# A change to a kernel

A Trainium2 kernel in raw Bass. Each change is traced through the code before it is run; then its result is given, and at the end why.

## The inputs

From the reference program:

~~~python
kernel_name = 'mk_flamingo_gated_d1_seqx_r8_d6c229'
~~~

The reference program's inputs, by name, type and shape:

~~~text
x: float32 [4, 256, 256]
ctx_2048: float32 [4, 256, 256]
g_xattn: float32 [1]
g_ffn: float32 [1]
L0_ffn_gate_w: float32 [8, 256]
L0_ffn_shared_gate_w: float32 [1, 256]
L0_ffn_wg: float32 [8, 176, 256]
L0_ffn_wu: float32 [8, 176, 256]
L0_ffn_wd: float32 [8, 256, 176]
L0_ffn_swg: float32 [704, 256]
L0_ffn_swu: float32 [704, 256]
L0_ffn_swd: float32 [256, 704]
~~~

## The kernel

This version passes the check below. Parts that the changes do not touch are left out, as marked.

~~~python
# ... lines 1 to 4 stand in the diff
B, S, D = 4, 256, 256
T = B * S
TILES = T // P
HALVES = 2
HT = TILES // HALVES
HN = HT * P
HB = B // HALVES
BT = S // P
KC = D // P
E, TOP = 8, 4
EI, SI = 176, 704
ROWS = E * EI + SI
FULL = ROWS // P
LAST = ROWS - FULL * P
UNITS = FULL + 1
MOE = E * EI // P
assert E * EI % P == 0
SHORT = UNITS - MOE - 1
# ... lines 23 to 29 stand in the diff
WC = GU + D
GUL = KC * P
LN_EPS = 1e-5
FP8_MAX, ACT_EPS, W_EPS = 448.0, 1e-4, 1e-6
EXP_BITS = 0x7F800000
SUBNORMAL = 2.0 ** -6
MAGIC = 1.5 * 2.0 ** 20
# ... lines 37 to 41 left out
def flamingo_gated_block(nc, xs, ctx_t, g_x, g_f, gate_t, w_full, w_last, out_t):
    rows_dram = nc.dram_tensor("rows_dram", (HALVES, G, HN), F32).ap()
    with ExitStack() as stack:
        def sb(name, shape, dt=F32):
            return stack.enter_context(nc.sbuf_tensor(name, shape, dt))
# ... lines 47 to 58 left out
        x1t = sb("x1t", [P, KC, T])
        h_hi = sb("h_hi", [P, KC, T], F32R)
        h_lo = sb("h_lo", [P, KC, T], F32R)
# ... lines 62 to 78 left out
        safe_c = sb("safe_c", [P, HALVES, CB])
        scl_c = sb("scl_c", [P, HALVES, CB])
        deq = sb("deq", [P, TILES, KC, 2])
# ... lines 82 to 93 stand in the diff
        earlier = sb("earlier", [P, E, E])
        rank = sb("rank", [P, HT, E])
        wsum = sb("wsum", [P, HT, 2])
        comb = sb("comb", [P, HT, G])
        comb_rows = sb("comb_rows", [G, HN])
        mix_b = sb("mix_b", [P, MOE, HN])
        sg_b = sb("sg_b", [P, HN])
        w_raw = sb("w_raw", [P, RING, WC])
        w_hi = sb("w_hi", [P, 2, WC], F32R)
        w_lo = sb("w_lo", [P, 2, WC], F32R)
        silu = sb("silu", [P, 2, HN])
        a_hi = sb("a_hi", [P, 2, HN], F32R)
        a_lo = sb("a_lo", [P, 2, HN], F32R)
# ... lines 107 to 112 stand in the diff
        OUT = bank[3:5]
        P0, P1, P2 = bank[5:8]
        BLK = (P0, P0)
        QT = (GATE, OUT[0], P1, P1)
        ATT = ((UP[0], UP[1]), (P1, P2), (P0, P2), (P0, P2))
        X1T = (OUT[1], P0, P1, P0)
        Y2T = (OUT[0], P1, P1, P2)
        LOGIT = (P0, P1)
        LOGIT_T = (P2, P0)
        COMBT = (P1, P2)
# ... lines 123 to 126 left out
        w_landed = [sem(f"w_landed{i}") for i in range(RING)]
# ... lines 128 to 132 left out
        tanh_done, gate_hi_done, gate_split = sem("tanh_done"), sem("gate_hi_done"), sem("gate_split")
# ... lines 134 to 139 left out
        logits_ready, logits_copied, logits_t = sem("logits_ready"), sem("logits_copied"), sem("logits_t")
        lg_ready, ex_in_ready, ex_ready = sem("lg_ready"), sem("ex_in_ready"), sem("ex_ready")
# ... lines 142 to 144 left out
        xq_ready, xqt_psum, xqt_ready = sem("xq_ready"), sem("xqt_psum"), sem("xqt_ready")
        att_ready, res0_ready = sem("att_ready"), sem("res0_ready")
        x1_ready, y2_ready = sem("x1_ready"), sem("y2_ready")
        var1_ready, rstd1_ready = sem("var1_ready"), sem("rstd1_ready")
        x1t_psum, x1t_copied = sem("x1t_psum"), sem("x1t_copied")
        y2t_psum, h_hi_done, h_lo_done = sem("y2t_psum"), sem("h_hi_done"), sem("h_lo_done")
# ... lines 151 to 154 left out
        a_hi_done, a_lo_done = sem("a_hi_done"), sem("a_lo_done")
        out_done, out_read, fin_done = sem("out_done"), sem("out_read"), sem("fin_done")
# ... lines 157 to 170 left out
        def _(sp):
            def load_x(b):
                sp.dma_start(x[:, tile_slice(b), :], xs[:, tile_slice(b), :]).then_inc(x_landed[b], 16)
            def load_w(n):
                c, slot = ORDER[n % UNITS], n % RING
                if n >= RING:
                    sp.wait_ge(d_lo_done, n - RING + 1)
                    sp.wait_ge(gu_lo_done, n - RING + 1)
                if c < FULL:
                    sp.dma_start(w_raw[:, slot, :], w_full[c]).then_inc(w_landed[slot], 16)
                else:
                    sp.dma_start(w_raw[:, slot, 0:GUL + D], w_last).then_inc(w_landed[slot], 16)
            def spread_rows(h):
# ... lines 184 to 186 left out
                if h == 1:
                    sp.wait_ge(out_read, 2)
                sp.dma_start(sg_b[:], rows_dram[h, E:G, :].to_broadcast((P, HN))).then_inc(sg_landed, 16)
# ... lines 190 to 198 left out
            sp.dma_start(gate_raw[:, :, 0:GP], gate_t).then_inc(gate_w_landed, 16)
            sp.dma_start(g_raw[:, 0:1], g_x.to_broadcast((P, 1))).then_inc(gates_landed, 16)
            sp.dma_start(g_raw[:, 1:2], g_f.to_broadcast((P, 1))).then_inc(gates_landed, 16)
            load_w(0)
            load_w(1)
            load_x(2)
# ... lines 205 to 220 stand in the diff
                sp.dma_start(out_t[k, :, HN:T], fin[:, k, :]).then_inc(stored, 16)
            sp.wait_ge(stored, 16 * HALVES * KC)
        @block.gpsimd
        def _(pool):
            nc.gpsimd.memzero(gate_raw[:]).then_inc(gate_zeroed, 1)
            nc.gpsimd.memset(eye[:], 0.0).then_inc(ident_filled, 1)
# ... lines 227 to 229 left out
            nc.gpsimd.affine_select(out=eye[:], in_=eye[:], compare_op=ALU.not_equal, fill=1.0, base=0,
                                    pattern=[[-1, P]], channel_multiplier=1).then_inc(ident_filled, 1)
            nc.gpsimd.memset(earlier[:], 0.0).then_inc(ident_filled, 1)
# ... lines 233 to 238 stand in the diff
                nc.gpsimd.tensor_tensor(root[:, b], ve[:, b], halves[:], ALU.pow).then_inc(root_ready, 1)
            def inverse_std1(b):
                pool.wait_ge(var1_ready, b + 1)
                nc.gpsimd.tensor_tensor(rstd1[:, tile_slice(b)], ve1[:, tile_slice(b)], halves[:, 0, :], ALU.pow)\
                    .then_inc(rstd1_ready, 1)
            def add_magic(b):
                pool.wait_ge(ctx_magic, b - HB + 1)
                val = cw[:, b].rearrange("p k n c -> p (k n c)")
                nc.gpsimd.tensor_tensor(val, val, ce[:, b].rearrange("p k n c -> p (k n c)"), ALU.add).then_inc(pool_did, 1)
            def subtract_magic(b):
                pool.wait_ge(pool_did, b - HB + 1)
                nc.gpsimd.tensor_tensor(cq[:, b].rearrange("p k c -> p (k c)"), cw[:, b].rearrange("p k n c -> p (k n c)"),
                                        ce[:, b].rearrange("p k n c -> p (k n c)"), ALU.subtract).then_inc(cq_ready[b], 1)
            def low_gu(n):
                cols = GUL if n % UNITS == SHORT else GU
                pool.wait_ge(gu_hi_done, n + 1)
                nc.gpsimd.tensor_tensor(w_lo[:, n % 2, 0:cols], w_raw[:, n % RING, 0:cols],
                                        w_hi[:, n % 2, 0:cols].bitcast(F32), ALU.subtract).then_inc(gu_lo_done, 1)
            def low_d(n):
                rows, at = (LAST, GUL) if n % UNITS == SHORT else (P, GU)
# ... lines 259 to 293 stand in the diff
        def _(a):
# ... lines 295 to 301 stand in the diff
                    last = nc.scalar.activation(xc[:, j].rearrange("p k c -> p (k c)"), x[:, j, :], ACT.Identity,
                                                bias=neg_mean[:, j:j + 1])
                last.then_inc(centred, 1)
            def scale_ctx(b):
                h, per = b // HB, 2 * KC
                a.wait_ge(ctx_scales, h + 1)
                for i in range(per):
                    at = (b % HB) * per + i
                    last = nc.scalar.activation(cw[:, b, i // 2, i % 2, :], cw[:, b, i // 2, i % 2, :], ACT.Copy,
                                                scale=scl_c[:, h, at:at + 1])
                last.then_inc(ctx_scaled, 1)
            def scale_x(b):
                a.wait_ge(mul_x_ready, b + 1)
                for j in tiles(b):
                    for k in range(KC):
                        last = nc.scalar.activation(xc[:, j, k, :], xc[:, j, k, :], ACT.Copy, scale=mul_x[:, j, k:k + 1])
                last.then_inc(x_scaled, 1)
            def copy_xqt(b):
                a.wait_ge(xqt_psum, b + 1)
                nc.scalar.activation(xqt[:, b], qt_view(b), ACT.Copy).then_inc(xqt_ready, 1)
            def residual0(b):
                a.wait_ge(att_ready, b + 1)
                a.wait_ge(deq_ready, b // HB + 1)
                for jj, j in enumerate(tiles(b)):
                    for n in range(2):
                        last = nc.scalar.activation(y2[:, j, n * P:(n + 1) * P], ATT[b][0][:, jj * D + n * P:jj * D + (n + 1) * P],
                                                    ACT.Copy, scale=deq[:, j, 0, n:n + 1])
                last.then_inc(res0_ready, 1)
            def copy_x1t(b):
                a.wait_ge(x1t_psum, b + 1)
                nc.scalar.activation(x1t[:, :, b * S:(b + 1) * S], X1T[b][:].rearrange("p (k t) -> p k t", k=KC), ACT.Copy)\
                    .then_inc(x1t_copied, 1)
            def high_h(b):
                a.wait_ge(y2t_psum, b + 1)
                nc.scalar.activation(h_hi[:, :, b * S:(b + 1) * S], Y2T[b][:].rearrange("p (k t) -> p k t", k=KC), ACT.Copy)\
# ... lines 337 to 349 stand in the diff
                    a.wait_ge(rows_stored, 16)
                nc.scalar.activation(comb_rows[:], COMBT[h][0:G, :], ACT.Copy).then_inc(rows_ready, 1)
            def high_gu(n):
                cols = GUL if n % UNITS == SHORT else GU
                a.wait_ge(w_landed[n % RING], 16 * (n // RING + 1))
                if n >= 2:
                    if (n - 2) % UNITS == SHORT:
                        a.wait_ge(gate_done, n - 1)
                    else:
# ... lines 359 to 366 stand in the diff
                a.wait_ge(gate_done, n + 1)
                if i < SHORT:
                    nc.scalar.activation(silu[:, n % 2, :], GATE[:], ACT.Silu).then_inc(silu_done, 1)
                elif i == SHORT:
                    nc.scalar.activation(silu[0:LAST, n % 2, :], GATE[0:LAST, :], ACT.Silu).then_inc(silu_done, 1)
                else:
                    nc.scalar.activation(GATE[:], GATE[:], ACT.Silu).then_inc(silu_done, 1)
            def high_a(n):
                rows = LAST if n % UNITS == SHORT else P
                a.wait_ge(act_done, n + 1)
                nc.scalar.activation(a_hi[0:rows, n % 2, :], UP[n % 2][0:rows, :], ACT.Copy).then_inc(a_hi_done, 1)
            def front(n):
                if n + 1 < 2 * UNITS:
                    high_gu(n + 1)
            def middle(n):
                silu_unit(n)
                high_d(n)
            def unit(n):
                front(n)
                middle(n)
                high_a(n)
# ... lines 388 to 391 left out
            nc.scalar.activation(g_tanh[:], g_raw[:], ACT.Tanh).then_inc(tanh_done, 1)
            scale_ctx(0)
            scale_x(1)
            scale_ctx(1)
# ... lines 396 to 485 stand in the diff
            steps = [0]
            def did(ins):
                steps[0] += 1
                ins.then_inc(dve_did, 1)
                return steps[0]
            def after(step):
                v.wait_ge(dve_did, step)
# ... lines 493 to 498 left out
            def moments(which, src, b):
                for j in tiles(b):
                    last = nc.vector.bn_stats(bn[:, which, j, :], src[:, j, :])
                after(did(last))
                for j in tiles(b):
                    last = nc.vector.bn_aggr(mv[:, which, j, :], bn[:, which, j, :])
# ... lines 505 to 517 left out
            def scales_ctx(h):
# ... lines 519 to 521 left out
                nc.vector.tensor_scalar(scl_c[:, h, :], scl_c[:, h, :], FP8_MAX, None, ALU.mult).then_inc(ctx_scales, 1)
# ... lines 523 to 543 left out
            def max_x(b):
                v.wait_ge(centred, b + 1)
                return did(nc.vector.tensor_reduce(amax_x[:, tile_slice(b), :], xc[:, tile_slice(b)],
                                                   op=ALU.max, axis=AX.X, apply_absolute_value=True))
# ... lines 548 to 555 left out
            def exponents_x(b):
                v.wait_ge(x_scaled, b + 1)
                flat = "p j k c -> p (j k c)"
                return did(exponents(xe[:, tile_slice(b)].rearrange(flat), xc[:, tile_slice(b)].rearrange(flat)))
            def magic_x(b, exponents_step):
                after(exponents_step)
                mag = xe[:, tile_slice(b)].rearrange("p j k c -> p (j k c)")
                return did(nc.vector.tensor_scalar(mag, mag, SUBNORMAL, MAGIC, ALU.max, ALU.mult))
            def round_x(b, magic_step):
                flat = "p j k c -> p (j k c)"
                val, mag = xc[:, tile_slice(b)].rearrange(flat), xe[:, tile_slice(b)].rearrange(flat)
                after(magic_step)
                after(did(nc.vector.tensor_tensor(val, val, mag, ALU.add)))
                nc.vector.tensor_tensor(xq[:, tile_slice(b)].rearrange(flat), val, mag, ALU.subtract).then_inc(xq_ready, 1)
            def dequant_scales(h):
# ... lines 571 to 583 left out
                last.then_inc(deq_ready, 1)
            def residual1(b):
                v.wait_ge(att_ready, b + 1)
                v.wait_ge(deq_ready, b // HB + 1)
                for jj, j in enumerate(tiles(b)):
                    for n in range(2):
                        ns = slice(n * P, (n + 1) * P)
                        last = nc.vector.scalar_tensor_tensor(x1[:, j, ns], ATT[b][1][:, jj * D + n * P:jj * D + (n + 1) * P],
# ... lines 592 to 598 left out
            def stats_x1(b):
                v.wait_ge(x1_ready, b + 1)
                moments(1, x1, b)
                nc.vector.tensor_scalar(ve1[:, tile_slice(b)], mv[:, 1, tile_slice(b), 1], LN_EPS, None, ALU.add)\
                    .then_inc(var1_ready, 1)
            def norm_x1(b):
                v.wait_ge(rstd1_ready, b + 1)
                for j in tiles(b):
                    last = nc.vector.tensor_scalar(y2[:, j, :], x1[:, j, :], mv[:, 1, j, 0:1], rstd1[:, j:j + 1],
                                                   ALU.subtract, ALU.mult)
                last.then_inc(y2_ready, 1)
            def low_h(b):
                ts = slice(b * S, (b + 1) * S)
# ... lines 612 to 621 stand in the diff
                v.wait_ge(lg_ready, h + 1)
                l = lg[:, :, 0:E]
                li = l.unsqueeze(3).to_broadcast((P, HT, E, E))
                lj = l.unsqueeze(2).to_broadcast((P, HT, E, E))
                maxed = did(nc.vector.tensor_reduce(lmax[:], l, op=ALU.max, axis=AX.X))
                equal = did(nc.vector.tensor_tensor(eq[:], lj, li, ALU.is_equal))
                after(maxed)
                nc.vector.tensor_tensor(ex_in[:, :, 0:E], l, lmax[:].unsqueeze(2).to_broadcast((P, HT, E)), ALU.subtract)
                nc.vector.tensor_scalar(ex_in[:, :, E:G], lg[:, :, E:G], -1.0, None, ALU.mult).then_inc(ex_in_ready, 1)
                nc.vector.tensor_tensor(gt[:], lj, li, ALU.is_gt)
                return equal
            def route_rank(equal):
                after(equal)
                after(did(nc.vector.tensor_tensor(eq[:], eq[:], earlier[:].unsqueeze(1).to_broadcast((P, HT, E, E)), ALU.mult)))
                after(did(nc.vector.tensor_tensor(gt[:], gt[:], eq[:], ALU.add)))
                return did(nc.vector.tensor_reduce(rank[:], gt[:], op=ALU.add, axis=AX.X))
            def route_weigh(h, ranked):
                after(ranked)
                v.wait_ge(ex_ready, h + 1)
# ... lines 641 to 648 left out
                nc.vector.tensor_copy(comb[:, :, E:G], wsum[:, :, 1:2]).then_inc(comb_done, 1)
            def mixed(n):
                c = ORDER[n % UNITS]
                v.wait_ge(silu_done, n + 1)
                v.wait_ge(mix_landed[c], 16 * len(SEGMENTS[c]) * (n // UNITS + 1))
                nc.vector.tensor_tensor(silu[:, n % 2, :], GATE[:], mix_b[:, c, :], ALU.mult).then_inc(mixed_done, 1)
            def gated(n):
                i = n % UNITS
                if i > SHORT:
                    v.wait_ge(mixed_done, mixes(n))
                else:
                    v.wait_ge(silu_done, n + 1)
                if i == SHORT:
                    if n >= 2:
                        v.wait_ge(a_lo_done, n - 1)
                    nc.vector.tensor_tensor(UP[n % 2][0:LAST, :], silu[0:LAST, n % 2, :], GATE[LAST:2 * LAST, :], ALU.mult)\
                        .then_inc(act_done, 1)
                else:
# ... lines 667 to 676 stand in the diff
                gated(n)
# ... lines 678 to 697 stand in the diff
            stats_x(0)
            max_ctx(0)
            scales_x(0, max_x(0))
# ... lines 701 to 712 left out
            round_x(1, mag_x1)
            exp_c1 = exponents_ctx(1)
            dequant_scales(0)
            mag_c1 = magic_ctx(1, exp_c1)
            round_ctx(1, mag_c1)
            residual_sum(0, residual1(0))
# ... lines 719 to 777 stand in the diff
            residual_sum(2, part_2)
            low_a(12)
            stats_x1(2)
            acts(13)
            norm_x1(2)
            low_a(13)
            part_3 = residual1(3)
            acts(14)
            residual_sum(3, part_3)
            low_a(14)
            stats_x1(3)
            acts(15)
# ... lines 790 to 818 stand in the diff
                pe.wait_ge(ctx_amax, HB * (h + 1))
                if h == 0:
                    pe.wait_ge(consts, 1)
                else:
                    pe.wait_ge(logits_copied, 1)
                nc.tensor.transpose(BLK[h][0:CB, 0:P], amax_c[:, h, :], eye[:]).then_inc(ctx_amax_t, 1)
# ... lines 825 to 828 left out
            def transpose_xq(b):
                pe.wait_ge(xq_ready, b + 1)
                if b == 2:
                    pe.wait_ge(rows_ready, 1)
                if b == 3:
                    pe.wait_ge(xqt_ready, 3)
                view = qt_view(b)
                for jj, j in enumerate(tiles(b)):
                    for k in range(KC):
                        last = nc.tensor.transpose(view[:, k, jj * P:(jj + 1) * P], xq[:, j, k, :], eye_b[:])
                last.then_inc(xqt_psum, 1)
            def attend(b):
# ... lines 841 to 847 left out
                for k in range(KC):
                    for jj in range(BT):
                        last = nc.tensor.matmul(ATT[b][k][:, jj * D:(jj + 1) * D], xqt[:, b, k, jj * P:(jj + 1) * P],
                                                cq[:, b, k, :], start=True, stop=True)
                last.then_inc(att_ready, 1)
            def transpose_tokens(b, src, dst, done):
                for k in range(KC):
                    for jj, j in enumerate(tiles(b)):
                        last = nc.tensor.transpose(dst[b][:, k * S + jj * P:k * S + (jj + 1) * P], src[:, j, k * P:(k + 1) * P], eye[:])
                last.then_inc(done, 1)
            def transpose_x1(b):
                pe.wait_ge(x1_ready, b + 1)
                if b == 2:
                    pe.wait_ge(xqt_ready, 4)
                transpose_tokens(b, x1, X1T, x1t_psum)
            def transpose_y2(b):
                pe.wait_ge(y2_ready, b + 1)
# ... lines 865 to 867 left out
            def three_passes(out, w, x_of, start, stop):
                blocks = len(w)
                for k in range(blocks):
                    for i, (a, b) in enumerate(((0, 0), (0, 1), (1, 0))):
                        last = nc.tensor.matmul(out, w[k][a], x_of[k][b], start=(start and k == 0 and i == 0),
                                                stop=(stop and k == blocks - 1 and i == 2))
                return last
            def tokens(h):
                ts = slice(h * HN, (h + 1) * HN)
# ... lines 877 to 894 stand in the diff
                for jj in range(HT):
                    last = nc.tensor.transpose(COMBT[h][0:G, jj * P:(jj + 1) * P], comb[:, jj, :], eye[:])
                last.then_inc(comb_psum, 1)
            def w_gu(n, which):
                at = which * KC * P
                return [(w_hi[:, n % 2, at + k * P:at + (k + 1) * P], w_lo[:, n % 2, at + k * P:at + (k + 1) * P])
                        for k in range(KC)]
            def keep_clock_up(count):
                for _ in range(count):
                    nc.tensor.matmul(GATE[:], eye_b[:], xqt[:, 0].rearrange("p k t -> p (k t)"), start=True, stop=True)
            def gate(n):
                h, i = n // UNITS, n % UNITS
                pe.wait_ge(gu_lo_done, n + 1)
                if i == 0:
                    pe.wait_ge(h_lo_done, HB * (h + 1))
# ... lines 910 to 917 left out
                three_passes(GATE[:], w_gu(n, 0), tokens(h), True, True).then_inc(gate_done, 1)
            def up(n):
                if n % UNITS == SHORT:
                    return
                if n >= 2:
                    pe.wait_ge(a_lo_done, n - 1)
# ... lines 924 to 942 stand in the diff
                gate(n)
                up(n)
                down(n - 1)
            ctx_block_max(0)
            ctx_spread_max(0)
            transpose_xq(0)
            attend(0)
            transpose_xq(1)
# ... lines 951 to 975 stand in the diff
            ctx_spread_max(1)
            up(6)
            down(5)
            unit(7)
            unit(8)
            gate(9)
# ... lines 982 to 997 stand in the diff
            transpose_y2(2)
            up(14)
            down(13)
            gate(15)
            transpose_x1(3)
            up(15)
            down(14)
            gate(16)
# ... lines 1006 to 1026 stand in the diff
    import numpy as np
    import concourse.bacc as bacc
    from concourse.bass_utils import run_bass_kernel_spmd
    a = {k: np.asarray(v) for k, v in inputs.items()}
    xs = np.ascontiguousarray(a["x"].reshape(TILES, P, D).transpose(1, 0, 2))
    ctx_t = np.ascontiguousarray(a["ctx_2048"].reshape(B, D, KC, P).transpose(3, 0, 2, 1))
    gate = np.concatenate([a["L0_ffn_gate_w"], a["L0_ffn_shared_gate_w"], np.zeros((GP - G, D), np.float32)])
    gate_t = np.ascontiguousarray(gate.reshape(GP, KC, P).transpose(2, 1, 0))
    gw = np.concatenate([a["L0_ffn_wg"].reshape(E * EI, D), a["L0_ffn_swg"]])
    uw = np.concatenate([a["L0_ffn_wu"].reshape(E * EI, D), a["L0_ffn_swu"]])
    dw = np.concatenate([a["L0_ffn_wd"].transpose(0, 2, 1).reshape(E * EI, D), a["L0_ffn_swd"].T])
    def cols(w, chunks, rows):
        return w.reshape(chunks, rows, KC, P).transpose(0, 3, 2, 1).reshape(chunks, P, KC * rows)
# ... lines 1040 to 1046 stand in the diff
              "w_full": w_full, "w_last": w_last}
    nc = bacc.Bacc("TRN2", target_bir_lowering=False, num_devices=1)
    args = [nc.dram_tensor(n, v.shape, mybir.dt.from_np(v.dtype), kind="ExternalInput").ap() for n, v in arrays.items()]
    out_t = nc.dram_tensor("out_t", (KC, P, T), F32, kind="ExternalOutput").ap()
# ... lines 1051 to 1054 left out
~~~

## The check

Each version is built for the chip and then run in the instruction-level simulator with its race detector on. The run must end, and the outputs must be finite and agree with the reference within bounds. A version can fail by a data race, a semaphore race, a deadlock, NaN or inf, wrong values, a read of memory that it has not written, or a refusal by the build. The simulator fills memory that was never written with NaN and refuses most reads of bytes that still belong to an earlier tile.

## Change 1, to the kernel above

~~~diff
--- before.py
+++ after.py
@@ -1,4 +1,5 @@
 from contextlib import ExitStack
+from math import e as EULER
 import concourse.bass as bass
 from concourse import mybir
 P = 128
@@ -23,7 +24,7 @@
 ORDER = [*range(MOE, UNITS), *range(MOE)]
 SEGMENTS = [[(e, max(e * EI - c * P, 0), min((e + 1) * EI - c * P, P)) for e in range(E)
              if e * EI < (c + 1) * P and (e + 1) * EI > c * P] for c in range(MOE)]
-RING = 6
+RING = 12
 G = E + 1
 GP = G + 1
 GU = 2 * KC * P
@@ -82,12 +83,12 @@
         g_raw = sb("g_raw", [P, 2])
         g_tanh = sb("g_tanh", [P, 2])
         gate_raw = sb("gate_raw", [P, KC, P])
-        gate_hi = sb("gate_hi", [P, KC, P], F32R)
-        gate_lo = sb("gate_lo", [P, KC, P], F32R)
-        lg_rows = sb("lg_rows", [GP, HN])
+        gate_hl = sb("gate_hl", [P, KC, P], F32R)
+        lg_rows = sb("lg_rows", [2 * GP, HN])
         lg = sb("lg", [P, HT, GP])
         lmax = sb("lmax", [P, HT])
         ex_in = sb("ex_in", [P, HT, G])
+        euler = sb("euler", [P, HT, G])
         ex = sb("ex", [P, HT, G])
         gt = sb("gt", [P, HT, E, E])
         eq = sb("eq", [P, HT, E, E])
@@ -107,6 +108,7 @@
         fin = sb("fin", [P, 2, HN])
         eye = sb("eye", [P, P])
         eye_b = sb("eye_b", [P, P], BF16)
+        fold = sb("fold", [2 * GP, GP])
         bank = [stack.enter_context(nc.psum_tensor(f"bank{i}", [P, HN], F32)) for i in range(8)]
         GATE = bank[0]
         UP = bank[1:3]
@@ -205,16 +207,17 @@
             load_x(3)
             for b in (2, 3):
                 sp.dma_start(cw[:, b], ctx_t[:, b]).then_inc(ctx_landed[b], 16)
-            for n in range(2, 9):
+            for n in range(2, RING):
                 load_w(n)
             spread_rows(0)
-            for n in range(9, 26):
+            for n in range(RING, RING + UNITS + 1):
                 load_w(n)
             for k in range(KC):
                 sp.wait_ge(fin_done, k + 1)
                 sp.dma_start(out_t[k, :, 0:HN], fin[:, k, :]).then_inc(stored, 16)
+            load_w(RING + UNITS + 1)
             spread_rows(1)
-            for n in range(26, 2 * UNITS):
+            for n in range(RING + UNITS + 2, 2 * UNITS):
                 load_w(n)
             for k in range(KC):
                 sp.wait_ge(fin_done, KC + k + 1)
@@ -233,6 +236,8 @@
             pool.wait_ge(ident_filled, 3)
             nc.gpsimd.affine_select(out=earlier[:], in_=earlier[:], compare_op=ALU.is_ge, fill=1.0, base=0,
                                     pattern=[[-1, E], [1, E]], channel_multiplier=0)
+            nc.gpsimd.tensor_tensor(fold[:], eye[0:2 * GP, 0:GP], eye[0:2 * GP, GP:2 * GP], ALU.add)
+            nc.gpsimd.memset(euler[:], EULER)
             nc.gpsimd.tensor_copy(eye_b[:], eye[:]).then_inc(consts, 1)
             def roots(b):
                 pool.wait_ge(var_ready, b + 1)
@@ -259,35 +264,56 @@
                 pool.wait_ge(d_hi_done, n + 1)
                 nc.gpsimd.tensor_tensor(w_lo[0:rows, n % 2, GU:WC], w_raw[0:rows, n % RING, at:at + D],
                                         w_hi[0:rows, n % 2, GU:WC].bitcast(F32), ALU.subtract).then_inc(d_lo_done, 1)
+            def low_gate_w():
+                pool.wait_ge(gate_hi_done, 1)
+                nc.gpsimd.tensor_tensor(gate_hl[:, :, GP:2 * GP], gate_raw[:, :, 0:GP], gate_hl[:, :, 0:GP].bitcast(F32),
+                                        ALU.subtract).then_inc(gate_split, 1)
+            def exp_router(h):
+                pool.wait_ge(ex_in_ready, h + 1)
+                nc.gpsimd.tensor_tensor(ex[:], euler[:], ex_in[:], ALU.pow).then_inc(ex_ready, 1)
             def weights(n):
                 low_gu(n + 1)
                 low_d(n)
             roots(0)
             roots(1)
+            pool.wait_ge(xq_ready, 2)
+            low_gate_w()
             low_gu(0)
             inverse_std1(0)
             inverse_std1(1)
+            pool.wait_ge(y2_ready, 2)
             weights(0)
+            exp_router(0)
             weights(1)
+            weights(2)
+            low_gu(4)
             roots(2)
-            weights(2)
-            weights(3)
+            low_d(3)
+            weights(4)
             roots(3)
-            for n in range(4, 8):
+            for n in range(5, 10):
                 weights(n)
             add_magic(2)
-            weights(8)
+            weights(10)
             subtract_magic(2)
-            weights(9)
+            weights(11)
             add_magic(3)
-            weights(10)
+            weights(12)
             subtract_magic(3)
-            weights(11)
+            low_gu(14)
             inverse_std1(2)
-            weights(12)
-            weights(13)
+            low_d(13)
+            weights(14)
+            low_gu(16)
             inverse_std1(3)
-            for n in range(14, 2 * UNITS - 1):
+            low_d(15)
+            weights(16)
+            weights(17)
+            weights(18)
+            low_gu(20)
+            exp_router(1)
+            low_d(19)
+            for n in range(20, 2 * UNITS - 1):
                 weights(n)
             low_d(2 * UNITS - 1)
         @block.scalar
@@ -295,7 +321,7 @@
             a.dma_start(x[:, 1:BT, :], xs[:, 1:BT, :]).then_inc(x_landed[0], 16)
             for b in range(HB):
                 a.dma_start(cw[:, b], ctx_t[:, b]).then_inc(ctx_landed[b], 16)
-            a.preload_act_table(ACT.Exp)
+            a.preload_act_table(ACT.Silu)
             def centre(b):
                 a.wait_ge(var_ready, b + 1)
                 for j in tiles(b):
@@ -337,13 +363,10 @@
                     .then_inc(h_hi_done, 1)
             def high_gate_w():
                 a.wait_ge(gate_w_landed, 16)
-                nc.scalar.activation(gate_hi[:], gate_raw[:], ACT.Copy).then_inc(gate_hi_done, 1)
+                nc.scalar.activation(gate_hl[:], gate_raw[:], ACT.Copy).then_inc(gate_hi_done, 1)
             def copy_logits(h):
                 a.wait_ge(logits_ready, h + 1)
-                nc.scalar.activation(lg_rows[:], LOGIT[h][0:GP, :], ACT.Copy).then_inc(logits_copied, 1)
-            def exp_router(h):
-                a.wait_ge(ex_in_ready, h + 1)
-                nc.scalar.activation(ex[:], ex_in[:], ACT.Exp).then_inc(ex_ready, 1)
+                nc.scalar.activation(lg_rows[:], LOGIT[h][0:2 * GP, :], ACT.Copy).then_inc(logits_copied, 1)
             def copy_comb(h):
                 a.wait_ge(comb_psum, h + 1)
                 if h == 1:
@@ -359,8 +382,8 @@
                         a.wait_ge(up_done, ups(n - 2))
                 nc.scalar.activation(w_hi[:, n % 2, 0:cols], w_raw[:, n % RING, 0:cols], ACT.Copy).then_inc(gu_hi_done, 1)
             def high_d(n):
-                rows, at = (LAST, GUL) if n % UNITS == SHORT else (P, GU)
-                nc.scalar.activation(w_hi[0:rows, n % 2, GU:WC], w_raw[0:rows, n % RING, at:at + D], ACT.Copy)\
+                at = GUL if n % UNITS == SHORT else GU
+                nc.scalar.activation(w_hi[:, n % 2, GU:WC], w_raw[:, n % RING, at:at + D], ACT.Copy)\
                     .then_inc(d_hi_done, 1)
             def silu_unit(n):
                 i = n % UNITS
@@ -396,90 +419,87 @@
             copy_xqt(0)
             high_gate_w()
             high_gu(0)
+            high_d(0)
+            high_gu(1)
             copy_xqt(1)
             residual0(0)
             residual0(1)
             copy_x1t(0)
+            copy_x1t(1)
             high_h(0)
-            copy_x1t(1)
             high_h(1)
-            unit(0)
-            front(1)
             copy_logits(0)
-            middle(1)
-            high_a(1)
-            front(2)
-            exp_router(0)
-            middle(2)
+            silu_unit(0)
+            high_a(0)
+            unit(1)
+            unit(2)
+            front(3)
+            copy_comb(0)
+            middle(3)
             centre(2)
-            high_a(2)
-            front(3)
-            middle(3)
             high_a(3)
             front(4)
+            middle(4)
             centre(3)
-            middle(4)
             high_a(4)
             front(5)
-            copy_comb(0)
             middle(5)
             scale_x(2)
             high_a(5)
             front(6)
             middle(6)
-            scale_ctx(2)
+            scale_x(3)
             high_a(6)
             front(7)
             middle(7)
-            scale_x(3)
+            scale_ctx(2)
             high_a(7)
             front(8)
             middle(8)
             scale_ctx(3)
             high_a(8)
             front(9)
+            middle(9)
             copy_xqt(2)
-            middle(9)
             high_a(9)
-            unit(10)
+            front(10)
+            middle(10)
+            copy_xqt(3)
+            high_a(10)
             front(11)
-            copy_xqt(3)
             middle(11)
             residual0(2)
             high_a(11)
             unit(12)
             front(13)
+            middle(13)
             copy_x1t(2)
-            middle(13)
             residual0(3)
             high_a(13)
             front(14)
+            middle(14)
             high_h(2)
-            middle(14)
             high_a(14)
             front(15)
+            middle(15)
             copy_x1t(3)
-            middle(15)
             high_a(15)
             front(16)
+            silu_unit(16)
             high_h(3)
-            middle(16)
+            high_d(16)
             high_a(16)
-            unit(17)
-            front(18)
+            front(17)
             copy_logits(1)
-            middle(18)
-            high_a(18)
-            front(19)
-            exp_router(1)
-            middle(19)
-            high_a(19)
-            unit(20)
-            front(21)
+            middle(17)
+            high_a(17)
+            unit(18)
+            unit(19)
+            front(20)
+            middle(20)
             copy_comb(1)
-            middle(21)
-            high_a(21)
-            for n in range(22, 2 * UNITS):
+            high_a(20)
+            for n in range(21, 2 * UNITS):
                 unit(n)
         @block.vector
         def _(v):
@@ -612,10 +632,6 @@
                 v.wait_ge(h_hi_done, b + 1)
                 nc.vector.tensor_tensor(h_lo[:, :, ts], Y2T[b][:].rearrange("p (k t) -> p k t", k=KC),
                                         h_hi[:, :, ts].bitcast(F32), ALU.subtract).then_inc(h_lo_done, 1)
-            def split_gate_w():
-                v.wait_ge(gate_hi_done, 1)
-                nc.vector.tensor_tensor(gate_lo[:], gate_raw[:], gate_hi[:].bitcast(F32), ALU.subtract)\
-                    .then_inc(gate_split, 1)
             def route_compare(h):
                 v.wait_ge(logits_t, h + 1)
                 nc.vector.tensor_copy(lg[:], LOGIT_T[h][:, 0:HT * GP].rearrange("p (j g) -> p j g", j=HT)).then_inc(lg_ready, 1)
@@ -667,10 +683,13 @@
                     v.wait_ge(up_done, ups(n))
                     nc.vector.tensor_tensor(UP[n % 2][:], silu[:, n % 2, :], UP[n % 2][:], ALU.mult).then_inc(act_done, 1)
             def low_a(n):
-                rows = LAST if n % UNITS == SHORT else P
                 v.wait_ge(a_hi_done, n + 1)
-                nc.vector.tensor_tensor(a_lo[0:rows, n % 2, :], UP[n % 2][0:rows, :], a_hi[0:rows, n % 2, :].bitcast(F32),
-                                        ALU.subtract).then_inc(a_lo_done, 1)
+                if n % UNITS == SHORT:
+                    nc.vector.tensor_tensor(a_hi[LAST:2 * LAST, n % 2, :], UP[n % 2][0:LAST, :],
+                                            a_hi[0:LAST, n % 2, :].bitcast(F32), ALU.subtract).then_inc(a_lo_done, 1)
+                else:
+                    nc.vector.tensor_tensor(a_lo[:, n % 2, :], UP[n % 2][:], a_hi[:, n % 2, :].bitcast(F32),
+                                            ALU.subtract).then_inc(a_lo_done, 1)
             def acts(n):
                 if n % UNITS > SHORT:
                     mixed(n)
@@ -678,20 +697,20 @@
             def unit(n):
                 acts(n)
                 low_a(n)
-            def add_shared(h):
+            def weigh_shared(h):
                 v.wait_ge(sg_landed, 16 * (h + 1))
                 if h == 1:
                     v.wait_ge(stored, 16 * KC)
                 for k in range(KC):
                     v.wait_ge(out_done, 2 * KC * h + k + 1)
                     nc.vector.tensor_tensor(fin[:, k, :], OUT[k][:], sg_b[:], ALU.mult).then_inc(out_read, 1)
+            def add_shared(h, k):
+                v.wait_ge(out_read, KC * h + k + 1)
+                xt = x1t[:, k, h * HN:(h + 1) * HN]
+                return did(nc.vector.scalar_tensor_tensor(xt, fin[:, k, :], g_tanh[:, 1:2], xt, ALU.mult, ALU.add))
+            def finish(h, added):
                 for k in range(KC):
-                    v.wait_ge(out_read, KC * h + k + 1)
-                    xt = x1t[:, k, h * HN:(h + 1) * HN]
-                    did(nc.vector.scalar_tensor_tensor(xt, fin[:, k, :], g_tanh[:, 1:2], xt, ALU.mult, ALU.add))
-            def finish(h, step):
-                after(step)
-                for k in range(KC):
+                    after(added[k])
                     v.wait_ge(out_done, 2 * KC * h + KC + k + 1)
                     nc.vector.scalar_tensor_tensor(fin[:, k, :], OUT[k][:], g_tanh[:, 1:2], x1t[:, k, h * HN:(h + 1) * HN],
                                                    ALU.mult, ALU.add).then_inc(fin_done, 1)
@@ -719,59 +738,60 @@
             part_1 = residual1(1)
             stats_x1(0)
             residual_sum(1, part_1)
+            stats_x1(1)
             norm_x1(0)
-            stats_x1(1)
-            split_gate_w()
             norm_x1(1)
             low_h(0)
             low_h(1)
-            unit(0)
+            equal_0 = route_compare(0)
+            acts(0)
+            low_a(0)
+            ranked_0 = route_rank(equal_0)
             acts(1)
+            route_weigh(0, ranked_0)
+            low_a(1)
+            acts(2)
+            low_a(2)
             stats_x(2)
-            low_a(1)
-            equal_0 = route_compare(0)
-            acts(2)
             max_ctx(2)
-            low_a(2)
-            ranked_0 = route_rank(equal_0)
             acts(3)
-            max_x_2 = max_x(2)
             low_a(3)
-            route_weigh(0, ranked_0)
             stats_x(3)
             acts(4)
+            low_a(4)
+            max_x_2 = max_x(2)
             max_ctx(3)
-            low_a(4)
             scales_x(2, max_x_2)
+            acts(5)
+            low_a(5)
             max_x_3 = max_x(3)
-            acts(5)
             block_max_ctx(1)
-            low_a(5)
             scales_x(3, max_x_3)
+            acts(6)
+            weigh_shared(0)
+            low_a(6)
             scales_ctx(1)
-            acts(6)
+            acts(7)
             exp_x2 = exponents_x(2)
-            add_shared(0)
-            low_a(6)
             mag_x2 = magic_x(2, exp_x2)
-            acts(7)
+            low_a(7)
+            exp_x3 = exponents_x(3)
+            mag_x3 = magic_x(3, exp_x3)
+            acts(8)
+            round_x(2, mag_x2)
+            low_a(8)
             exp_c2 = exponents_ctx(2)
-            low_a(7)
             magic_ctx(2, exp_c2)
-            round_x(2, mag_x2)
-            acts(8)
-            exp_x3 = exponents_x(3)
-            low_a(8)
-            mag_x3 = magic_x(3, exp_x3)
             acts(9)
+            round_x(3, mag_x3)
+            low_a(9)
             exp_c3 = exponents_ctx(3)
-            low_a(9)
             magic_ctx(3, exp_c3)
-            round_x(3, mag_x3)
             acts(10)
+            low_a(10)
             dequant_scales(1)
-            low_a(10)
             acts(11)
+            shared_0 = [add_shared(0, 0)]
             low_a(11)
             part_2 = residual1(2)
             acts(12)
@@ -790,29 +810,30 @@
             norm_x1(3)
             low_a(15)
             low_h(2)
-            acts(16)
+            mixed(16)
             low_h(3)
+            gated(16)
+            shared_0.append(add_shared(0, 1))
             low_a(16)
             acts(17)
             low_a(17)
-            finish(0, steps[0])
+            finish(0, shared_0)
             acts(18)
             low_a(18)
             equal_1 = route_compare(1)
+            ranked_1 = route_rank(equal_1)
             acts(19)
+            route_weigh(1, ranked_1)
             low_a(19)
-            ranked_1 = route_rank(equal_1)
-            acts(20)
-            low_a(20)
-            route_weigh(1, ranked_1)
-            for n in range(21, UNITS + SHORT + 1):
+            for n in range(20, UNITS + SHORT + 1):
                 unit(n)
             acts(UNITS + SHORT + 1)
-            add_shared(1)
+            weigh_shared(1)
             low_a(UNITS + SHORT + 1)
+            shared_1 = [add_shared(1, 0), add_shared(1, 1)]
             for n in range(UNITS + SHORT + 2, 2 * UNITS):
                 unit(n)
-            finish(1, steps[0])
+            finish(1, shared_1)
         @block.tensor
         def _(pe):
             def ctx_block_max(h):
@@ -877,18 +898,23 @@
                 return [(h_hi[:, k, ts], h_lo[:, k, ts]) for k in range(KC)]
             def router(h):
                 pe.wait_ge(gate_split, 1)
-                pe.wait_ge(h_lo_done, HB * (h + 1))
+                pe.wait_ge(h_hi_done, HB * (h + 1))
                 if h == 0:
                     pe.wait_ge(x1t_copied, 2)
-                three_passes(LOGIT[h][:], [(gate_hi[:, k, :], gate_lo[:, k, :]) for k in range(KC)], tokens(h), True, True)\
-                    .then_inc(logits_ready, 1)
+                ts = slice(h * HN, (h + 1) * HN)
+                for k in range(KC):
+                    nc.tensor.matmul(LOGIT[h][:], gate_hl[:, k, :], h_hi[:, k, ts], start=(k == 0), stop=False)
+                pe.wait_ge(h_lo_done, HB * (h + 1))
+                for k in range(KC):
+                    last = nc.tensor.matmul(LOGIT[h][:], gate_hl[:, k, :], h_lo[:, k, ts], start=False, stop=(k == KC - 1))
+                last.then_inc(logits_ready, 1)
             def transpose_logits(h):
                 pe.wait_ge(logits_copied, h + 1)
                 if h == 1:
                     pe.wait_ge(x1t_copied, 4)
                 for jj in range(HT):
-                    last = nc.tensor.transpose(LOGIT_T[h][:, jj * GP:(jj + 1) * GP], lg_rows[:, jj * P:(jj + 1) * P],
-                                               eye[0:GP, 0:GP])
+                    last = nc.tensor.matmul(LOGIT_T[h][:, jj * GP:(jj + 1) * GP], lg_rows[:, jj * P:(jj + 1) * P], fold[:],
+                                            start=True, stop=True)
                 last.then_inc(logits_t, 1)
             def transpose_comb(h):
                 pe.wait_ge(comb_done, h + 1)
@@ -924,19 +950,28 @@
                 three_passes(UP[n % 2][:], w_gu(n, 1), tokens(n // UNITS), True, True).then_inc(up_done, 1)
             def down(n):
                 h, i = n // UNITS, n % UNITS
-                rows = LAST if i == SHORT else P
                 start, stop = i in (0, SHORT + 1), i in (SHORT, UNITS - 1)
                 pe.wait_ge(d_lo_done, n + 1)
-                pe.wait_ge(a_lo_done, n + 1)
                 if start:
                     if i == 0 and h == 1:
                         pe.wait_ge(fin_done, KC)
                     if i == SHORT + 1:
                         pe.wait_ge(out_read, KC * (h + 1))
+                cols = [slice(GU + k * P, GU + (k + 1) * P) for k in range(KC)]
+                if i == SHORT:
+                    pe.wait_ge(a_lo_done, n + 1)
+                    for k in range(KC):
+                        nc.tensor.matmul(OUT[k][:], w_hi[:, n % 2, cols[k]], a_hi[:, n % 2, :], start=start, stop=False)
+                        nc.tensor.matmul(OUT[k][:], w_lo[0:LAST, n % 2, cols[k]], a_hi[0:LAST, n % 2, :],
+                                         start=False, stop=stop).then_inc(out_done, 1)
+                    return
+                pe.wait_ge(a_hi_done, n + 1)
                 for k in range(KC):
-                    ks = slice(GU + k * P, GU + (k + 1) * P)
-                    last = three_passes(OUT[k][:], [(w_hi[0:rows, n % 2, ks], w_lo[0:rows, n % 2, ks])],
-                                        [(a_hi[0:rows, n % 2, :], a_lo[0:rows, n % 2, :])], start, stop)
+                    nc.tensor.matmul(OUT[k][:], w_hi[:, n % 2, cols[k]], a_hi[:, n % 2, :], start=start, stop=False)
+                    nc.tensor.matmul(OUT[k][:], w_lo[:, n % 2, cols[k]], a_hi[:, n % 2, :], start=False, stop=False)
+                pe.wait_ge(a_lo_done, n + 1)
+                for k in range(KC):
+                    last = nc.tensor.matmul(OUT[k][:], w_hi[:, n % 2, cols[k]], a_lo[:, n % 2, :], start=False, stop=stop)
                     if stop:
                         last.then_inc(out_done, 1)
             def unit(n):
@@ -951,25 +986,23 @@
             attend(1)
             keep_clock_up(9)
             transpose_x1(0)
+            keep_clock_up(4)
             transpose_x1(1)
+            keep_clock_up(2)
             transpose_y2(0)
-            keep_clock_up(9)
             transpose_y2(1)
-            keep_clock_up(3)
+            keep_clock_up(2)
+            router(0)
             gate(0)
+            transpose_logits(0)
             up(0)
-            router(0)
-            gate(1)
-            transpose_logits(0)
-            up(1)
-            down(0)
+            unit(1)
             unit(2)
+            transpose_comb(0)
             unit(3)
-            gate(4)
-            transpose_comb(0)
-            up(4)
-            down(3)
+            unit(4)
             gate(5)
+            up(5)
             ctx_block_max(1)
             down(4)
             gate(6)
@@ -982,16 +1015,18 @@
             transpose_xq(2)
             up(9)
             down(8)
-            unit(10)
+            gate(10)
+            transpose_xq(3)
+            up(10)
+            down(9)
             gate(11)
             attend(2)
-            transpose_xq(3)
             up(11)
             down(10)
             unit(12)
             gate(13)
+            transpose_x1(2)
             attend(3)
-            transpose_x1(2)
             up(13)
             down(12)
             gate(14)
@@ -1006,21 +1041,18 @@
             transpose_y2(3)
             up(16)
             down(15)
+            router(1)
             gate(17)
+            transpose_logits(1)
             up(17)
-            router(1)
             down(16)
-            gate(18)
-            transpose_logits(1)
-            up(18)
-            down(17)
+            unit(18)
             unit(19)
-            unit(20)
-            gate(21)
+            gate(20)
             transpose_comb(1)
-            up(21)
-            down(20)
-            for n in range(22, 2 * UNITS):
+            up(20)
+            down(19)
+            for n in range(21, 2 * UNITS):
                 unit(n)
             down(2 * UNITS - 1)
 def kernel(**inputs):
@@ -1040,7 +1072,7 @@
     cut = FULL * P
     w_full = np.ascontiguousarray(np.concatenate(
         [cols(gw[:cut], FULL, P), cols(uw[:cut], FULL, P), dw[:cut].reshape(FULL, P, D)], axis=2))
-    last_d = np.concatenate([dw[cut:], np.zeros((P - LAST, D), np.float32)])
+    last_d = np.concatenate([dw[cut:], dw[cut:]])
     w_last = np.ascontiguousarray(np.concatenate(
         [cols(np.concatenate([gw[cut:], uw[cut:]]), 1, 2 * LAST)[0], last_d], axis=1))
     arrays = {"xs": xs, "ctx_t": ctx_t, "g_x": a["g_xattn"], "g_f": a["g_ffn"], "gate_t": gate_t,
~~~

### Trace

1. The hunks in order.
   - Import of `EULER`; `RING` 6→12 (`w_raw`, `w_landed`).
   - `gate_hi`/`gate_lo` become `gate_hl`; `lg_rows` gets 20 rows; new `euler` and `fold`.
   - SP: `load_w` ranges move around `spread_rows`.
   - Pool: builds `fold` and `euler`; takes `low_gate_w` and `exp_router` (pow); new order.
   - ACT: preloads Silu; `high_gate_w` fills `gate_hl`; `copy_logits` reads 20 rows; `high_d` uses all partitions; new order.
   - DVE: loses `split_gate_w`; `low_a` of the short unit writes `a_hi[64:128]`; `add_shared` is split into `weigh_shared` and per-k `add_shared`; `finish` takes a list; new order.
   - PE: `router` is two groups of matmuls with the `h_lo_done` wait moved between them; `transpose_logits` is a matmul with `fold`; `down` is regrouped; new order.
   - Host: `last_d` duplicates the last 64 rows.

2. Constants. ROWS = 8·176+704 = 2112, FULL = 16, LAST = 64, UNITS = 17, MOE = 11, SHORT = 5, GP = 10, HN = 512. WC = 512+256 = 768. `w_raw` grows from 18432 to 36864 bytes a partition, while `gate_hl` replaces two tensors. Several allocations are left out, so the total cannot be formed; the visible large tensors sit well under the roughly 208 KiB of the Trainium skill's SBUF page.

3. SP ring. Loads 0..11 need no wait. Load 12 waits for `d_lo_done` 1; load 29 waits for 18, that is `low_d(17)`. The `fin` stores follow, then load 30. Does anything before `finish(0)` need load 30? `finish(0)` sits after `low_a(17)`, so no. `spread_rows(0)` comes after load 11 and needs `copy_comb(0)`, at unit 3. No cycle.

4. `fold` and `euler`. `pool.wait_ge(ident_filled, 3)` covers `eye`. `fold` is [20,10], with ones at p=g and p=g+10. PE waits for `consts` in `ctx_block_max(0)`, whose increment is on a later Pool instruction. Is `euler` visible to the Pool pow? `ex_in_ready` follows `logits_t`, which follows PE's wait for `consts`: ordered by a semaphore chain, as the GPSIMD warning on consecutive Pool instructions asks.

5. Router weights. ACT copies all of `gate_raw` (zero beyond column 9) into `gate_hl`, then `low_gate_w` waits for `gate_hi_done` and writes columns 10..19. Rows 0..9 of LOGIT are the high products and rows 10..19 the low ones; `fold` adds them. Each `fold` matmul has start=True in one bank, but nothing accumulates across the four, and clearing bits leaves data.

6. Short unit. `w_last` fills 128 partitions, so `high_d` reads written bytes. `a_hi[64:128]` receives `UP[0:64] - a_hi[0:64]`, with one PSUM and one SBUF input. Could it overwrite what `down(n-2)` reads? `high_a(n)` follows `silu_unit(n)`, which waits for `gate_done` n+1, issued after `down(n-2)`; the DVE write waits for `a_hi_done` n+1. The K=128 matmul yields w_hi·a_hi + w_hi·a_lo, then w_lo·a_hi follows. `out_done` still rises by 2 at i=5 and i=16.

7. First half, slots and order. `high_d(0)` and `high_gu(1)` move early, with no previous reader. `high_gu(2)` waits for `up_done` of unit 0; PE reaches `up(0)` after `transpose_logits(0)`, fed by `copy_logits(0)`, which ACT issues before. Pool serves `low_gu(1)`, `low_d(0)`, `exp_router(0)`; DVE has done `route_compare(0)` by then, and `route_weigh(0)` gets `ex_ready`. No cycle.

8. Middle, unit 6. DVE `weigh_shared(0)` after `acts(6)` waits for `down(5)`, which needs `low_a(5)`, already issued. `down(6)` waits for `out_read` 2. At unit 10, `transpose_xq(3)` needs `round_x(3)` (after `acts(9)`) and `copy_xqt(2)` (before `high_a(9)`). At unit 13, `transpose_x1(2)` waits for `x1_ready` 3 and `xqt_ready` 4, so ATT[2]'s banks have been read when `attend(3)` writes them. These close.

9. `add_shared(0,k)` updates `x1t` in place at units 11 and 16. ACT wrote `x1t` before `high_h(1)`, and `low_h(1)` waited for `h_hi_done` 2. `finish` waits on `added[k]`. Ordered.

10. Banks of the router. `LOGIT = (P0, P1)` and `Y2T = (OUT[0], P1, P1, P2)`. For h=0 the router writes P0, whose X1T[1] was copied (`x1t_copied` 2). For h=1 it writes P1, which holds Y2T[2]. Its readers are `high_h(2)` on ACT and, on DVE, `low_h(2)`: `Y2T[b][:]... h_hi[...]..., ALU.subtract).then_inc(h_lo_done, 1)`.

11. Is `low_h(2)` ordered before `router(1)`? The old code waited for `h_lo_done` 4 before any matmul. The new code waits for `gate_split` and `h_hi_done` 4, issues `nc.tensor.matmul(LOGIT[h][:], gate_hl[:, k, :], h_hi[:, k, ts], start=(k == 0), stop=False)`, and only then `pe.wait_ge(h_lo_done, HB * (h + 1))`. `h_hi_done` 4 covers the ACT read, since `high_h(2)` and `high_h(3)` are both counted. It does not cover DVE.

12. Another chain is sought. DVE runs `norm_x1(3)`, `low_a(15)`, `low_h(2)`, `mixed(16)`, `low_h(3)`, `gated(16)`, `low_a(16)`. PE runs `gate(16)`, `transpose_y2(3)`, `up(16)`, `down(15)`, `router(1)`.
    - `transpose_y2(3)` waits for `y2_ready` 4, from `norm_x1(3)`: before `low_h(2)`.
    - `up(16)` waits for `a_lo_done` 15, from `low_a(14)`.
    - `down(15)` waits for `a_lo_done` 16, from `low_a(15)`, directly before `low_h(2)`.
    - Pool's `d_lo_done` 16 rests on `inverse_std1(3)` and `high_d(15)`, both earlier in dependence.
    - ACT's `high_h(3)` needs `silu_unit(16)` and `y2t_psum` 4, neither of which follows `low_h(2)`.
    - `gate(16)` has some waits left out; the printed ones wait for `h_lo_done` only at i == 0. The left-out lines in `transpose_y2` number three, and they must also hold its transpose call; P2, the target of b=3, has no link to `low_h(2)`.
    No printed semaphore places `low_h(2)` before the write.

13. Timing agrees. After `low_a(15)`, DVE starts `low_h(2)`, 512 fp32 elements from PSUM. PE, released by the same increment, needs only the two last matmuls of `down(15)` and then writes P1. TensorE write with VectorE read on one bank and quadrant is a collision by the Trainium skill's PSUM page, and the read data may be overwritten.

14. Remaining places. `LOGIT_T[1]` is P0, guarded by `x1t_copied` 4. `COMBT[1]` is P2, last read by `low_h(3)`, and `gate(17)` waits for `h_lo_done` 4. `exp_router(1)` comes before `low_d(19)`; `ex_in_ready` 2 needs `route_compare(1)`, after `low_a(18)`, so no cycle. These close.

15. Weighing. The moved `h_lo_done` wait let overlap begin but had also guarded P1 for h=1. The expected first failure is an unordered PE write of P1 in `router(1)` against DVE's read in `low_h(2)`. The doubt is the few left-out lines of step 12.

Verdict before the run: it fails with a data race (chance of passing: 9 in 100).

### Result

The version failed with a data race.

~~~text
PsumBankConflict: PSUM bank conflict (core 0): PE WRITE(bank6) and the earlier DVE READ(bank6) both use PSUM bank 6, partitions 0-31, and nothing orders them: the earlier instruction is DVE instruction #203 and engine PE is only synchronized with DVE instructions through #202.
Prior Instruction I-1177 : DVE TensorTensor wait:S[h_hi_done]>=3 out=[dt.float32r@h_lo_set+512:[[2048, 128], [1024, 2], [1, 256]]] in=[dt.float32@bank6_set:[[512, 128], [1, 512]], dt.float32@h_hi_set+512:[[2048, 128], [1024, 2], [1, 256]]] op=AluOpType.subtract  update:S[h_lo_done]++1
Current Instruction I-1885 :  PE Matmult wait:S[h_hi_done]>=4 out=[dt.float32@bank6_set:[[512, 128], [1, 512]]] in=[dt.float32r@h_hi_set+512:[[2048, 128], [1, 512]], dt.float32r@gate_hl_set:[[256, 128], [1, 128]]] start_tensor_calc=True stop_tensor_calc=False tile_size=(128, 128) tile_position=(0, 0) 
~~~

## Trying a fix

Steps 11 and 12 found this: bank6 is P1, `h_hi_done` >= 4 belongs to the first matmul of `router(1)`, and DVE #203 is `low_h(2)`. PE knows DVE only through #202. A repair can supply `h_lo_done` 3 before that write.

~~~diff
--- before.py
+++ after.py
@@ -902,4 +902,6 @@
                 if h == 0:
                     pe.wait_ge(x1t_copied, 2)
+                else:
+                    pe.wait_ge(h_lo_done, HB + 1)
                 ts = slice(h * HN, (h + 1) * HN)
                 for k in range(KC):
~~~

For h=1 the wait is `h_lo_done` 3, so `low_h(2)` has read P1 before PE writes it. The increment of `low_h(3)` is uncounted but follows the counted ones on DVE. No deadlock arises: `low_h(2)` precedes `mixed(16)` and needs nothing from `router(1)`. For h=0 the target is P0, guarded by `x1t_copied` 2. A later fault that this one hid, in order or in values, is the remaining risk. Chance of passing: 83 in 100.

The patched version passed the check.

The run confirms that one wait, at h=1 only, orders the pair and that no second fault fails this check; the patched version was not run on a chip. The patch cures the fault. It gives up the overlap of the router's `h_hi` matmuls with `low_h(2)` and keeps that with `low_h(3)`, which reads P2. At h=0 the order is as the change left it; the printed code shows no second place to mend.

## Why change 1 failed

A PE write and a DVE read of one PSUM bank on the same partitions need an ordering. The message states the rule, and the Trainium skill's PSUM page states it by bank and quadrant.

Before the change, `pe.wait_ge(h_lo_done, HB * (h + 1))`, which is 4 at h=1, stood ahead of every router matmul, and `gate(17)`, which makes the same wait, stood ahead of `router(1)`; so PE was held until DVE had read the bank. The change moved the router's wait and also put `router(1)` ahead of `gate(17)`.

A run on a chip could go wrong whenever the two meet: that page gives a collision error and, mostly, wrong data for the reader.

The trace in hindsight. The forecast before the first run was right. Steps 10 to 12 decided it: the shared bank, the moved wait, and the last DVE link at `low_a(15)`. Step 13 is false in "needs only the two last matmuls of `down(15)`": the router's matmul also waits for `h_hi_done` 4, which needs `high_h(3)`. Step 12's search rested partly on left-out lines in `gate` and `transpose_y2`; the message settles that none of them orders the pair. The patched version keeps the ring, pow, short-unit and schedule changes of steps 3 to 9 and 14, so none of those fails this check.

To carry over. When a wait is moved past some matmuls to let them start early, check every earlier read or write by another engine of the PSUM bank they write, on the same partition quadrants, not just their operands: the moved wait may have been what held the bank until that engine was done with it.
